# A change to a kernel

A Trainium2 kernel in raw Bass. Each change is traced through the code before it is run; then its result is given, and at the end why.

## The inputs

From the reference program:

~~~python
kernel_name = 'mk_gnn_resnorm_d4_gnn_r16_f676d5'
~~~

The reference program's inputs, by name, type and shape:

~~~text
x: float32 [6250, 16]
src: int32 [200000]
dst: int32 [200000]
edge_attr_16: float32 [200000, 16]
edge_weight: float32 [200000]
edge_weight1: float32 [200000, 1]
L1_gnn_W_msg: float32 [16, 256]
L1_gnn_b_msg: float32 [256]
L1_gnn_W_attn: float32 [16, 256]
L1_gnn_b_attn: float32 [256]
L2_gnn_W: float32 [16, 16]
L2_gnn_b: float32 [16]
L3_gnn_eps1: float32 []
L3_gnn_w1a: float32 [16, 16]
L3_gnn_b1a: float32 [16]
L3_gnn_w1b: float32 [16, 16]
L3_gnn_b1b: float32 [16]
L3_gnn_eps2: float32 []
L3_gnn_w2a: float32 [16, 16]
L3_gnn_b2a: float32 [16]
L3_gnn_w2b: float32 [16, 16]
L3_gnn_b2b: float32 [16]
~~~

## The kernel

This version passes the check below. Parts that the changes do not touch are left out, as marked.

~~~python
import concourse.bass as bass
from concourse import mybir
from contextlib import ExitStack
# ... lines 4 to 10 stand in the diff
NB = -(-(N + 1) // P)
# ... lines 12 to 17 stand in the diff
OOB = float(1 << 20)
POISON = 1e30
TINY = 1e-30
EPS = 1e-5
DC = 7
Q = 7
QW = Q * D
DW = DC * D
NCH = NB // DC
PB = 4
F = D + 1
FROM = (0, 6, 10)
NEW = (0, 6, 12, D)
# ... lines 31 to 37 stand in the diff
BF = mybir.dt.bfloat16
HF = mybir.dt.float16
I32 = mybir.dt.int32
# ... lines 41 to 43 left out
def gnn_program(nc, x, src_in, dst_in, ew_in, ew1_in, ef_in, att_w, ident, dense_w, biases, eps, out):
    es = ExitStack()
    def sb(name, shape, dt=FP):
        return es.enter_context(nc.sbuf_tensor(name, shape, dt))
    def sem(name):
        return es.enter_context(nc.semaphore(name))
    def ring(name):
        return [sem(f"{name}_{i}") for i in range(2)]
    def dram(name, shape):
        return nc.dram_tensor(name, shape, FP).ap()
    with es:
# ... lines 55 to 57 left out
        top_tab = dram("top_tab", (P * AG, DD))
        quot_tab = nc.dram_tensor("quot_tab", (K, P), HF).ap()
        src = nc.dram_tensor("src_sorted", (P, K), I32).ap()
        dst = nc.dram_tensor("dst_sorted", (P + 2, K), I32).ap()
        ew, ew1, ef = dram("ew_sorted", (P, K)), dram("ew1_sorted", (P, K)), dram("ef_sorted", (P, K * F))
        place_tab = dram("place_tab", (NN, 1))
        idm = sb("idm", [P, P])
        ones = sb("ones", [P, P])
        edgei = sb("edgei", [P, 3], I32)
# ... lines 67 to 86 stand in the diff
        place = sb("place", [P, NB])
        below = sb("below", [P, NB])
        lower = sb("lower", [P, P])
        loweri = sb("loweri", [P, P], I32)
        key = sb("key", [P, 2], I32)
        rec = sb("rec", [P, 2 + F])
# ... lines 93 to 100 stand in the diff
        mring = sb("mring", [P, 2, U])
        pring = sb("pring", [P, 2], I32)
        parts = sb("parts", [P, NB, 3, D], BF)
        amask = sb("amask", [P, R, Q])
# ... lines 105 to 108 left out
        aidx = sb("aidx", [P, 2, G], I32)
# ... lines 110 to 115 left out
        dbuf = sb("dbuf", [P, 2, G + 1, DD])
        wide_buf = sb("wide_buf", [P, (G + 1) * 2 * DD + 2 * G * DD])
        bbuf = wide_buf[:, 0:(G + 1) * 2 * DD].rearrange("p (g t c) -> p g t c", t=2, c=DD)
# ... lines 119 to 124 stand in the diff
        slices = amax[:].rearrange("p a g c -> p (a g c)")[:, 0:2 * K].rearrange("p (a k) -> p a k", a=2).bitcast(I32)
        dsti = slices[:, 0, :]
        dstf = wide_buf[:, 0:K + 2]
        srci = slices[:, 1, :]
        raw = dbuf[:].rearrange("p a g c -> p (a g c)")
        quot = raw[:, 0:R * P].bitcast(HF)[:, 0:2 * R * P].rearrange("p (a e) -> p a e", a=2)
        picked = raw[:, R * P:R * P + R * QW].rearrange("p (r q c) -> p r q c", q=Q, c=D)
        quotT = raw[:, 0:(K // DW) * P // 2].bitcast(HF).rearrange("p (c q) -> p c q", q=P)
        flat = st[:].rearrange("p a g c -> p (a g c)")
        hot = [t[:, 0:Q * R * P // 2].bitcast(BF).rearrange("p (m e) -> p m e", m=Q)
               for t in (wide_buf, flat)]
# ... lines 136 to 142 stand in the diff
                 + [z[:].rearrange("p a g c -> p (a g c)")[:, 0:SW]]]
        x0 = sb("x0", [P, NB, D])
        xa = sb("xa", [P, NB, D])
        xb = sb("xb", [P, NB, D])
        got = sb("got", [P, NB, D])
        nt = sb("nt", [P, NB, D])
# ... lines 149 to 155 stand in the diff
        st1 = sb("st1", [P, NB])
        st2 = sb("st2", [P, NB])
# ... lines 158 to 163 stand in the diff
        s_copy = sem("s_copy")
        s_part = sem("s_part")
        s_total = sem("s_total")
# ... lines 167 to 185 left out
        s_iota = sem("s_iota")
        s_chain = sem("s_chain")
        s_loop = sem("s_loop")
        s_diag = sem("s_diag")
        s_rows = sem("s_rows")
        s_pidx = ring("s_pidx")
# ... lines 192 to 197 stand in the diff
        s_tail = sem("s_tail")
        s_turn = sem("s_turn")
        s_car = sem("s_car")
        s_back = sem("s_back")
        s_lead = sem("s_lead")
        s_att = [sem(f"s_att{i}") for i in range(NCH)]
# ... lines 204 to 208 left out
        s_dcp = sem("s_dcp")
        s_dmm = sem("s_dmm")
        s_asked = sem("s_asked")
# ... lines 212 to 218 stand in the diff
        a_got = ring("a_got")
        a_z = ring("a_z")
        a_tr = ring("a_tr")
# ... lines 222 to 230 left out
        HALF = NG // 2
        AHALF = AG // 2
        block = es.enter_context(nc.Block())
        @block.sync
        def _(sp):
# ... lines 236 to 263 stand in the diff
                sp.wait_ge(q["hot"][0], done + 1)
                load_quot(2, 0)
                with sp.Fori(0, HALF - 2) as j:
                    round_(j, True, True)
                round_(HALF - 2, True, False)
                round_(HALF - 1, False, False)
# ... lines 270 to 273 left out
            def attention_moves(features):
                states = [table.rearrange("(p k) c -> p k c", p=P) for table in state_tab]
                tops = top_tab.rearrange("(p g) c -> p (g c)", p=P)
                def load(g, s):
                    sp.dma_start(aidx[:, s, :], src[:, bass.ds(g * G, G)]).then_inc(a_idx[s], 16)
                    sp.dma_start(efs[:, s, :], features[:, bass.ds(g * (G * F), G * F)]).then_inc(a_ef[s], 16)
                def load_after(j, s):
                    sp.wait_ge(a_z[s], j)
                    sp.sem_inc(s_sp, 1)
                    load(2 * j + s, s)
                def put_states(j, s):
                    sp.wait_ge(a_st[s], j + 1)
                    sp.sem_inc(s_sp, 1)
                    for t in range(2):
                        sp.dma_start(states[t][:, bass.ds((2 * j + s) * G, G), :],
                                     st[:, s, :, t * DD:(t + 1) * DD]).then_inc(a_put[s], 16)
                def put_top(j, s):
                    sp.wait_ge(a_d[s], j + 1)
                    sp.sem_inc(s_sp, 1)
                    sp.dma_start(tops[:, bass.ds((2 * j + s) * DD, DD)], smax[:, 0, :]).then_inc(a_top, 16)
                def round_(j, more):
                    for s in range(2):
                        if more:
                            load_after(j + 2, s)
                        put_states(j, s)
                        put_top(j + s, 1 - s)
# ... lines 300 to 310 left out
            def sort():
                with sp.Fori(1, P + 1) as r:
                    sp.dma_start(srci, dst_in[bass.ds(r, 1), :].rearrange("a k -> (a k)").partition_broadcast(P)).then_inc(q_row, 16)
                    sp.wait_ge(q_rowu, r)
                    sp.sem_inc(s_sp, 1)
                sp.wait_ge(q_place, 2)
                sp.dma_start(place_tab.rearrange("(p b) c -> p (b c)", p=P), place[:]).then_inc(q_placed, 16)
                with sp.Fori(0, K) as k:
# ... lines 319 to 325 left out
                    sp.sem_inc(q_load, 1)
                    sp.wait_ge(q_done, k + 1)
                    sp.sem_inc(s_sp, 1)
            for dest, source in ((src, src_in), (ew, ew_in), (dst, dst_in), (ew1, ew1_in)):
# ... lines 330 to 354 left out
        def _(pool):
            def rows_at(ap):
                return bass.IndirectOffsetOnAxis(ap=ap, axis=0)
            def gather(dest, table, idx):
                return pool.indirect_dma_start(dest, None, table, rows_at(idx))
            def scatter(table, idx, source, **kw):
                return pool.indirect_dma_start(table, rows_at(idx), source, None, **kw)
# ... lines 362 to 383 stand in the diff
                    pool.wait_ge(q["put"][s], 16 * (done + HALF))
                fixes = 2 * n if n == 0 else 2 * n + 5
                gather(lead[:], run_tab[n], fidx[:, 0:1]).then_inc(s_fixed, 16)
                pool.wait_ge(s_lead, n + (1 if n == 0 else 2))
                scatter(run_tab[n], fidx[:, 0:1], lead2[:]).then_inc(s_fixed, 16)
                pool.wait_ge(s_fixed, 16 * (fixes + 2))
                for b in range(NB):
                    gather(got[:, b, :], run_tab[n], endi[:, b:b + 1]).then_inc(s_node[n], 16)
            def attention():
                def fetch(j, s, first):
                    pool.wait_ge(a_idx[s], 16 * (j + 1))
                    if not first:
                        pool.wait_ge(a_z[s], j)
                    pool.sem_inc(s_pool, 1)
                    for k in range(G):
                        gather(hsrc[:, s, k, :], feat[1], aidx[:, s, k:k + 1]).then_inc(a_got[s], 16)
                for s in range(2):
                    fetch(0, s, True)
                with pool.Fori(1, AHALF) as j:
# ... lines 403 to 406 left out
                pool.wait_ge(a_top, 16 * AG)
                pool.wait_ge(s_tail, 2)
                for t in range(2):
                    gather(st[:, 0, 0, t * DD:(t + 1) * DD], state_tab[t], fidx[:, 0:1]).then_inc(s_fixed, 16)
                gather(smax[:, 0, :], top_tab, fidx[:, 1:2]).then_inc(s_fixed, 16)
                pool.wait_ge(s_lead, 2)
                for t in range(2):
                    scatter(state_tab[t], fidx[:, 0:1], st[:, 0, 1, t * DD:(t + 1) * DD]).then_inc(s_fixed, 16)
                pool.wait_ge(s_fixed, 16 * 7)
                for c in range(NCH):
                    if c >= len(nodes):
                        pool.wait_ge(s_attu, c - len(nodes) + 1)
                        pool.sem_inc(s_pool, 1)
                    for b in range(DC):
                        for t in range(2):
                            gather(nodes[c % len(nodes)][:, b, t, :], state_tab[t],
                                   endi[:, c * DC + b:c * DC + b + 1]).then_inc(s_att[c], 16)
            def one(table):
                return table.rearrange("p (k c) -> (p k) c", c=1)
            def sort():
                pool.iota(loweri[:], [[1, P]], base=0, channel_multiplier=-1).then_inc(q_place, 1)
                pool.wait_ge(q_placed, 16)
                with pool.Fori(0, K) as k:
                    pool.wait_ge(q_load, k + 1)
                    pool.sem_inc(s_pool, 1)
                    gather(got_place[:], place_tab, key[:, 0:1]).then_inc(q_got, 16)
                    pool.wait_ge(q_spot, k + 1)
                    pool.sem_inc(s_pool, 1)
                    scatter(one(src), spot[:, 0:1], key[:, 1:2]).then_inc(q_put[0], 16)
                    scatter(one(dst), spot[:, 1:2], key[:, 0:1]).then_inc(q_put[0], 16)
                    scatter(one(ew), spot[:, 0:1], rec[:, 0:1]).then_inc(q_put[1], 16)
                    scatter(one(ew1), spot[:, 0:1], rec[:, 1:2]).then_inc(q_put[1], 16)
                    scatter(ef.rearrange("p (k c) -> (p k) c", c=F), spot[:, 0:1], rec[:, 2:2 + F]).then_inc(q_put[2], 16)
                    scatter(place_tab, spot[:, 2:3], tcol[:, 3:4], bounds_check=NN - 1, oob_is_err=False).then_inc(q_put[2], 16)
                    for i in range(3):
                        pool.wait_ge(q_put[i], k * 32 + 32)
                        pool.sem_inc(s_pool, 1)
                    pool.sem_inc(q_done, 1)
# ... lines 445 to 453 stand in the diff
            pool.wait_ge(s_flag, 1)
            unsorted = pool.value_load(flag[0:1, 0:1], min_val=0, max_val=P * K)
            with pool.If(unsorted > 0):
# ... lines 457 to 465 left out
        def _(act):
# ... lines 467 to 471 left out
            def dense(i):
                act.wait_ge(s_dtr, i + 1)
                nc.scalar.activation(vT[0:DW, 0:PB, :], ps[0:DW, 0, 0:PB * P].rearrange("p (c q) -> p c q", q=P), ACT.Copy)
                nc.scalar.activation(vT[0:DW, PB:NCH, :], ps[0:DW, 1, 0:(NCH - PB) * P].rearrange("p (c q) -> p c q", q=P),
                                     ACT.Copy).then_inc(s_dcp, 1)
            def load_lists(src, dst, signal):
# ... lines 478 to 480 left out
                act.dma_start(srci, src).then_inc(signal, 16)
# ... lines 482 to 491 left out
            with act.If(unsorted > 0):
                act.wait_ge(q_done, K)
                load_lists(src, dst, q_again)
            act.end_ifs()
            act.wait_ge(s_quot, 3)
            act.dma_start(quot_tab.rearrange("(c r) q -> r c q", r=DW), quotT[0:DW]).then_inc(s_quots, 16)
            act.wait_ge(s_zero, 2)
            for i in range(5):
                for c in range(DC):
                    act.dma_start(bd[c * D:(c + 1) * D, i, c * D:(c + 1) * D], dense_w[i]).then_inc(s_w, 16)
            for i in range(D):
                c = sum(i >= start for start in NEW[1:3])
# ... lines 504 to 515 stand in the diff
                    dest[:, s, lo:hi, :].rearrange("p g (i o) -> p g i o", o=D),
                    ps[:, lo:hi, :].rearrange("p g (i t o) -> p g i t o", t=2, o=D)[:, :, :, which, :], ACT.Copy)
            def products(j, s, first):
                for k in range(G):
                    act.wait_ge(a_tr[s], j * G + k + 1)
                    nc.scalar.activation(zT[0:CW, (s * G + k) % 2, :], ps[0:CW, G, 0:3 * P], ACT.Copy).then_inc(a_trs[s], 1)
# ... lines 522 to 524 left out
                    if k == HG + 1 and not first:
# ... lines 526 to 539 left out
            with act.Fori(1, AHALF - 1) as j:
# ... lines 541 to 547 left out
            for c in range(NCH):
                acted[0] += 1
                act.wait_ge(s_asked, acted[0])
                nc.scalar.activation(dbuf[:, c % 2, 0:DC, :], nodes[c % len(nodes)][:, :, 0, :], ACT.Ln).then_inc(s_ln, 1)
# ... lines 552 to 561 stand in the diff
        @block.tensor
        def _(pe):
            def carry(i, tails):
                pe.wait_ge(s_tail, 1 + i)
                for c, tail in enumerate(tails):
                    w = tail.shape[1]
                    last = nc.tensor.transpose(ps[0:w, c // PB, (c % PB) * P:(c % PB + 1) * P], tail, idm[:])
                last.then_inc(s_turn, 1)
                pe.wait_ge(s_car, 1 + i)
                for c, tail in enumerate(tails):
                    w = tail.shape[1]
                    source = cT[:, c, :] if w == P else carryT[:]
                    last = nc.tensor.transpose(ps[:, 2 + c // PB, (c % PB) * P:(c % PB) * P + w], source, idm[0:w, 0:w])
                last.then_inc(s_back, 1)
            def dense(i, w, v):
                pe.wait_ge(s_din, i + 1)
                for c in range(NCH):
                    last = nc.tensor.transpose(ps[0:DW, c // PB, (c % PB) * P:(c % PB + 1) * P],
                                               v[:, c * DC:(c + 1) * DC, :].rearrange("p b c -> p (b c)"), idm[:])
                last.then_inc(s_dtr, 1)
                pe.wait_ge(s_dcp, i + 1)
                for c in range(NCH):
                    last = nc.tensor.matmul(ps[:, 2 + c // PB, (c % PB) * DW:(c % PB + 1) * DW], vT[0:DW, c, :], bd[0:DW, w, :],
                                            start=True, stop=True)
                last.then_inc(s_dmm, 1)
            def narrow_pass(n):
                q, done = narrow, n * HALF
                pe.wait_ge(s_parts, n + 1)
                def fetch(j, s, first):
# ... lines 591 to 604 stand in the diff
                with pe.Fori(1 if n == 0 else 0, HALF) as j:
                    for s in range(2):
                        fetch(j, s, False)
# ... lines 608 to 610 left out
            nc.tensor.matmul(ps[:, 5, 0:1], ones[:], fcol[:, 4:5], start=True, stop=True).then_inc(s_total, 1)
            pe.wait_ge(s_flag, 1)
            unsorted = pe.value_load(flag[0:1, 0:1], min_val=0, max_val=P * K)
            with pe.If(unsorted > 0):
                with pe.Fori(0, K) as k:
                    pe.wait_ge(q_diag, k + 1)
                    nc.tensor.matmul(ps[:, 5, 0:P], ones[:], diag[:, 0, :], start=True, stop=True).then_inc(q_all, 1)
            pe.end_ifs()
            pe.wait_ge(s_quot, 1)
            for c in range(K // DW):
                last = nc.tensor.transpose(ps[0:DW, c // PB, (c % PB) * P:(c % PB + 1) * P], quotf[:, c * DW:(c + 1) * DW], idm[:])
            last.then_inc(s_quot, 1)
            pe.wait_ge(s_diag, 1)
            nc.tensor.matmul(ps[:, 4, 0:3 * P], ones[:], diag[:].rearrange("p a q -> p (a q)"), start=True, stop=True).then_inc(s_rows, 1)
            tail = [run[:, 1, U - 1, :]]
            narrow_pass(0)
            carry(0, tail)
            pe.wait_ge(s_w, 16 * (5 * DC + D))
            def turn(j, s, k):
                for c in range(3):
                    last = nc.tensor.transpose(ps[0:CW, G, c * P:(c + 1) * P], z[:, s, k, FROM[c] * F:FROM[c] * F + CW], idm[:])
                last.then_inc(a_tr[s], 1)
            def group(j, s, old):
# ... lines 634 to 637 left out
                for k in range(G):
# ... lines 639 to 643 left out
                    for c in range(3):
                        w = (NEW[c + 1] - NEW[c]) * 2 * D
                        last = nc.tensor.matmul(ps[:, k, NEW[c] * 2 * D:NEW[c] * 2 * D + w],
                                                zT[0:CW, (s * G + k) % 2, c * P:(c + 1) * P], wsb[0:CW, c, 0:w], start=True, stop=True)
                    if k in (HG - 1, G - 1):
                        last.then_inc(a_mm[s], 1)
# ... lines 650 to 668 left out
        def _(dve):
# ... lines 670 to 672 left out
            def link(ins):
                chained[0] += 1
                ins.then_inc(s_chain, 1)
                dve.wait_ge(s_chain, chained[0])
# ... lines 677 to 679 left out
            def hold(ins):
                looped[0] += 1
                ins.then_inc(s_loop, 1)
                dve.wait_ge(s_loop, looped[0])
            def wide(ap):
                return ap.unsqueeze(2).to_broadcast([P, ap.shape[1], D])
            def everywhere(row):
                return row.unsqueeze(1).to_broadcast([P, NB, D])
            def tt(dest, a, b, op):
                return v.tensor_tensor(dest, a, b, op)
# ... lines 690 to 694 left out
            def split(features):
                link(v.tensor_copy(parts[:, :, 0, :], features[:]))
                link(tt(nt[:], features[:], parts[:, :, 0, :], ALU.subtract))
                link(v.tensor_copy(parts[:, :, 1, :], nt[:]))
                link(tt(nt[:], nt[:], parts[:, :, 1, :], ALU.subtract))
                v.tensor_copy(parts[:, :, 2, :], nt[:]).then_inc(s_parts, 1)
            def dst_list(after):
                after(v.tensor_copy(dstf[:, 1:K + 1], dsti))
                after(v.tensor_copy(edgef[:], edgei[:]))
                after(v.tensor_copy(dstf[:, 0:1], edgef[:, 0:1]))
                after(v.tensor_copy(dstf[:, K + 1:K + 2], edgef[:, 2:3]))
            def sort():
# ... lines 707 to 709 left out
                def after(ins):
                    sorted_[0] += 1
                    ins.then_inc(q_chain, 1)
                    dve.wait_ge(q_chain, sorted_[0])
# ... lines 714 to 716 left out
                after(v.tensor_copy(lower[:], loweri[:]))
                after(v.tensor_scalar(lower[:], lower[:], 0.0, None, ALU.is_lt))
                after(v.memset(place[:], 0.0))
                with dve.Fori(0, P) as r:
# ... lines 721 to 727 stand in the diff
                v.memset(tcol[:], 0.0).then_inc(q_place, 1)
                with dve.Fori(0, K) as k:
                    q_start()
                    dve.wait_ge(q_load, k + 1)
                    node, rank, equals, new, last = (tcol[:, c:c + 1] for c in range(5))
                    after(v.tensor_copy(node, key[:, 0:1]))
                    v.tensor_scalar(diag[:, 0, :], idm[:], node, None, ALU.mult).then_inc(q_diag, 1)
                    dve.wait_ge(q_all, k + 1)
                    after(v.tensor_scalar(diag[:, 1, :], ps[:, 5, 0:P], node, 0.0, ALU.is_equal, ALU.add, accum_out=equals))
                    after(tt(diag[:, 2, :], diag[:, 1, :], lower[:], ALU.mult))
                    after(v.tensor_reduce(rank, diag[:, 2, :], AX.X, ALU.add))
                    dve.wait_ge(q_got, k * 16 + 16)
                    after(tt(new, got_place[:], rank, ALU.add))
                    after(v.tensor_copy(spot[:, 0:1], new))
                    after(v.tensor_scalar(spot[:, 1:2], new, float(K), None, ALU.add))
                    after(tt(new, got_place[:], equals, ALU.add))
                    after(tt(last, equals, rank, ALU.subtract))
                    after(v.tensor_scalar(last, last, 1.5, OOB, ALU.is_gt, ALU.mult))
                    tt(spot[:, 2:3], last, node, ALU.add).then_inc(q_spot, 1)
# ... lines 747 to 749 left out
                dst_list(after)
            dve.wait_ge(s_list, 16 * 5)
            dve.wait_ge(s_iota, 5)
            link(v.tensor_copy(nid[:], nidi[:]))
            dst_list(link)
            link(tt(junk[:], dstf[:, 1:K + 1], dstf[:, 2:K + 2], ALU.is_gt))
            v.tensor_reduce(fcol[:, 4:5], junk[:], AX.X, ALU.add).then_inc(s_part, 1)
            dve.wait_ge(s_total, 1)
            v.tensor_copy(flag[:], ps[:, 5, 0:1]).then_inc(s_flag, 1)
# ... lines 759 to 764 left out
            link(v.tensor_copy(count[:], counti[:]))
            srcf, trial = quot_src, junk[:]
            link(v.tensor_copy(srcf, srci))
# ... lines 768 to 774 stand in the diff
            link(tt(quotf, quotf, over, ALU.subtract))
            v.scalar_tensor_tensor(rem[:], quotf, -float(Q), srcf, ALU.mult, ALU.add).then_inc(s_quot, 1)
            dve.wait_ge(s_quot, 2)
            for b in range(4):
                chunks = min(PB, K // DW - b * PB)
                last = v.tensor_copy(quotT[0:DW, b * PB:b * PB + chunks, :],
                                     ps[0:DW, b, 0:chunks * P].rearrange("p (c q) -> p c q", q=P))
            last.then_inc(s_quot, 1)
            first = dstf[:, 1:2]
            link(tt(fcol[:, 0:1], first, dstf[:, 0:1], ALU.is_equal))
            link(tt(fcol[:, 1:2], edgef[:, 0:1], edgef[:, 1:2], ALU.is_equal))
            link(tt(fcol[:, 1:2], fcol[:, 0:1], fcol[:, 1:2], ALU.mult))
            link(v.tensor_scalar(diag[:, 0, :], idm[:], first, None, ALU.mult))
            link(v.tensor_scalar(diag[:, 1, :], idm[:], fcol[:, 0:1], None, ALU.mult))
            v.tensor_scalar(diag[:, 2, :], idm[:], fcol[:, 1:2], None, ALU.mult).then_inc(s_diag, 1)
            dve.wait_ge(s_rows, 1)
# ... lines 791 to 798 stand in the diff
                v.tensor_copy(pring[:, s:s + 1], pidx[:, bass.ds(g, 1)]).then_inc(s_pidx[s], 1)
            for s in range(2):
                next_slice(s, s)
            split(x0)
            dve.wait_ge(s_quots, 16)
            link(tt(keep, dstf[:, 1:K + 1], dstf[:, 0:K], ALU.is_equal))
# ... lines 805 to 814 stand in the diff
                mask = neg if most else keep
# ... lines 816 to 838 stand in the diff
                        if more or s == 0:
                            one_hots(j + s, 1 - s, first and s == 0)
                        pick(j, s)
                        hold(v.tensor_copy(mring[:, s, :], mask[:, bass.ds(g * U, U)]))
# ... lines 843 to 850 stand in the diff
                        if not first:
                            dve.wait_ge(q["put"][s], 16 * (done + j))
                        for c in range(D):
                            last = v.tensor_tensor_scan(run[:, s, :, c], mring[:, s, :], values[:, s, :, c], run[:, 1 - s, U - 1, c:c + 1],
# ... lines 855 to 884 stand in the diff
                link(tt(tailT[:, 1:P], ps[0:D, 0, 0:P - 1], rows[0:D, CONT_NEG if most else CONT, 1:P], ALU.add if most else ALU.mult))
                v.tensor_tensor_scan(carryT[:], rows[0:D, BOTH_NEG if most else BOTH, :], tailT[:], 0.0,
                                     ALU.add if most else ALU.mult, ALU.max if most else ALU.add).then_inc(s_car, 1)
                dve.wait_ge(s_back, i + 1)
                dve.wait_ge(s_fixed, 16 * (2 * i + (1 if i == 0 else 4)))
                tt(lead2[:], lead[:], ps[:, 2, 0:D], ALU.max if most else ALU.add).then_inc(s_lead, 1)
                dve.wait_ge(s_node[n], 16 * NB)
            def layer_norm(dest, source):
                link(v.tensor_reduce(st1[:], source[:], AX.X, ALU.add))
                link(v.tensor_scalar(st1[:], st1[:], 1.0 / D, None, ALU.mult))
                link(tt(nt[:], source[:], wide(st1[:]), ALU.subtract))
# ... lines 896 to 900 left out
            def attention():
# ... lines 902 to 909 left out
                def outer(j, s, first=False):
                    dve.wait_ge(a_ef[s], 16 * (j + 1))
                    dve.wait_ge(a_got[s], (j + 1) * (16 * G))
                    if not first:
                        dve.wait_ge(a_tr[s], j * G)
                    tt(z[:, s].rearrange("p g (i f) -> p g i f", f=F),
                       efs[:, s].rearrange("p (g f) -> p g f", f=F).unsqueeze(2).to_broadcast([P, G, D, F]),
                       hsrc[:, s].unsqueeze(3).to_broadcast([P, G, D, F]), ALU.mult).then_inc(a_z[s], 1)
                def ring_copy(j, s):
                    return v.tensor_copy(aring[:, s], resets[:, :, bass.ds((2 * j + s) * G, G)])
# ... lines 920 to 986 left out
                for i in range(2 * G - 1):
                    last = maxima_turn(0, 0, i)
# ... lines 989 to 1012 left out
                for half in range(2):
# ... lines 1014 to 1019 left out
                    last = tt(ab[:, half, 1, :], m, c, ALU.subtract)
# ... lines 1021 to 1023 left out
                for t in range(4):
                    link(tt(tT[:, t, :], tT[:, t, :], ab[:, t % 2, 1, :], ALU.mult))
                    last = v.tensor_tensor_scan(cT[:, t, :], ab[:, t % 2, 0, :], tT[:, t, :], 0.0, ALU.mult, ALU.add)
                last.then_inc(s_car, 1)
                dve.wait_ge(s_back, 2)
                dve.wait_ge(s_fixed, 16 * 5)
                mine, done, w = st[:, 0, 0, :], st[:, 0, 1, :], bbuf[:, 0]
# ... lines 1031 to 1035 left out
                for t in range(2):
                    part = slice(t * DD, (t + 1) * DD)
# ... lines 1038 to 1042 left out
                def sums(c):
                    dve.wait_ge(s_att[c], 32 * DC)
# ... lines 1045 to 1060 left out
                dve.wait_ge(s_attu, NCH)
            products = [0]
            def dense(dest, ins, b, relu):
                ins.then_inc(s_din, 1)
                products[0] += 1
                dve.wait_ge(s_dmm, products[0])
                for half, (lo, hi) in enumerate(((0, PB * DC), (PB * DC, NB))):
                    link(tt(dest[:, lo:hi, :], ps[:, 2 + half, 0:(hi - lo) * D].rearrange("p (b c) -> p b c", c=D),
                            bias[:, b, :].unsqueeze(1).to_broadcast([P, hi - lo, D]), ALU.add))
                if relu:
                    link(v.tensor_scalar(dest[:], dest[:], 0.0, None, ALU.max))
# ... lines 1072 to 1074 left out
            layer_norm(xa, got).then_inc(s_feat, 1)
# ... lines 1076 to 1078 left out
            layer_norm(xb, got).then_inc(s_feat, 1)
# ... lines 1080 to 1115 left out
            tt(nt[:], got[:], wide(bad[:]), ALU.add).then_inc(s_feat, 1)
# ... lines 1117 to 1147 left out
~~~

## The check

Each version is built for the chip and then run in the instruction-level simulator with its race detector on. The run must end, and the outputs must be finite and agree with the reference within bounds. A version can fail by a data race, a semaphore race, a deadlock, NaN or inf, wrong values, a read of memory that it has not written, or a refusal by the build. The simulator fills memory that was never written with NaN and refuses most reads of bytes that still belong to an earlier tile.

## Change 1, to the kernel above

~~~diff
--- before.py
+++ after.py
@@ -4,7 +4,9 @@
 P = 128
 N, E, D = 6250, 200000, 16
 U = 28
-R = 14
+R = 16
+TB = 2
+RB = R // TB
 A = U - R
 G = 7
 K = -(-E // (P * 2 * U)) * 2 * U
@@ -12,6 +14,8 @@
 NN = P * NB
 NG = K // U
 AG = K // G
+SL = (NB + 1) // 2
+NS = 2 * SL
 DD = D * D
 TW = 2 * DD
 BIG = 1e38
@@ -31,7 +35,7 @@
 CF = 6
 CW = CF * F
 HG = 4
-assert NB % 2 == 1 and NB // 2 + 1 < NG // 2 and NB % DC == 0 and K % (2 * G) == 0 and NG >= NB and G * D == DW
+assert NB % 2 == 1 and SL < NG // 2 and NB % DC == 0 and K % (2 * G) == 0 and NG % 2 == 0 and G * D == DW and R % TB == 0
 CONT, BOTH, CONT_NEG, BOTH_NEG = range(4)
 assert NB == Q * Q and PB * QW <= 512 and R <= 4 * PB and K % DW == 0
 FP = mybir.dt.float32
@@ -67,20 +71,19 @@
         edgef = sb("edgef", [P, 3])
         resets = sb("resets", [P, 2, K])
         neg, keep = resets[:, 0, :], resets[:, 1, :]
-        nidi = sb("nidi", [P, NG + 2], I32)
-        nid = sb("nid", [P, NG + 2])
-        pidx = sb("pidx", [P, NG])
-        cle = sb("cle", [P, NG])
-        clt = sb("clt", [P, NG])
+        nidi = sb("nidi", [P, NS + 2], I32)
+        nid = sb("nid", [P, NS + 2])
+        node_id = nid[:, 1:NS]
+        pidx = sb("pidx", [P, NS])
+        cle = sb("cle", [P, NS])
         full = sb("full", [P, NB])
-        endf = sb("endf", [P, NB])
+        endf = sb("endf", [P, NS])
         endi = sb("endi", [P, NB], I32)
         counti = sb("counti", [P, 2, Q], I32)
         count = sb("count", [P, 2, Q])
         rem = sb("rem", [P, K], BF)
         fcol = sb("fcol", [P, 5])
         fidx = sb("fidx", [P, 3], I32)
-        diag = sb("diag", [P, 3, P])
         frow = sb("frow", [P, P])
         rows = sb("rows", [P, 4, P])
         flag = sb("flag", [P, 1], I32)
@@ -93,8 +96,8 @@
         got_place = sb("got_place", [P, 1])
         tcol = sb("tcol", [P, 6])
         spot = sb("spot", [P, 3], I32)
-        sidx = sb("sidx", [P, 2, U], I32)
-        wts = sb("wts", [P, 2, U])
+        sidx = sb("sidx", [P, K], I32)
+        cidx = sb("cidx", [P, 2, A], I32)
         msg = sb("msg", [P, 2, U, D])
         val = sb("val", [P, 2, U, D])
         run = sb("run", [P, 2, U, D])
@@ -119,6 +122,10 @@
         mbuf = wide_buf[:, (G + 1) * 2 * DD:].rearrange("p (a g c) -> p a g c", a=2, c=DD)
         amax = sb("amax", [P, 2, G, DD])
         smax = sb("smax", [P, G - 1, DD])
+        spare = smax[:].rearrange("p g c -> p (g c)")
+        vT = spare[:, 0:NCH * P].rearrange("p (c q) -> p c q", q=P)
+        diag = spare[:, NCH * P:(NCH + 3) * P].rearrange("p (a q) -> p a q", q=P)
+        wts = z[:].rearrange("p a g c -> p (a g c)")[:, 0:K]
         st = sb("st", [P, 2, G, TW])
         stt = sb("stt", [P, 2, DD])
         ab = sb("ab", [P, 2, 2, P])
@@ -136,7 +143,7 @@
         junk = sb("junk", [P, K])
         quotf = flat[:, 0:K]
         quot_src = flat[:, K:2 * K]
-        compared = flat[:, 0:NG * P].rearrange("p (b q) -> p b q", b=NG)
+        compared = flat[:, 0:NS * P].rearrange("p (b q) -> p b q", b=NS)
         SW = DC * 2 * DD
         nodes = [t.rearrange("p (b t c) -> p b t c", t=2, c=DD) for t in
                  [wide_buf[:, i * SW:(i + 1) * SW] for i in range(2)] + [flat[:, i * SW:(i + 1) * SW] for i in range(2)]
@@ -149,7 +156,6 @@
         nu = sb("nu", [P, NB, D])
         tT = nt[:].rearrange("p b c -> p (b c)")[:, 0:6 * P].rearrange("p (t q) -> p t q", q=P)
         cT = nu[:].rearrange("p b c -> p (b c)")[:, 0:6 * P].rearrange("p (t q) -> p t q", q=P)
-        vT = sb("vT", [P, NCH, P])
         bd = sb("bd", [P, 5, DW])
         bias = sb("bias", [P, 5, D])
         epsb = sb("epsb", [P, 2])
@@ -158,6 +164,7 @@
         st3 = sb("st3", [P, NB])
         bad = sb("bad", [P, NB])
         ps = es.enter_context(nc.psum_tensor("ps", [P, 8, 512], FP))
+        slot = [ps[:, 4 * s:4 * s + 4, :].rearrange("p b (t c) -> p (b t) c", c=P) for s in range(2)]
         s_list = sem("s_list")
         s_const = sem("s_const")
         s_zero = sem("s_zero")
@@ -192,6 +199,7 @@
         s_slice = ring("s_slice")
         s_pool = sem("s_pool")
         s_sp = sem("s_sp")
+        s_pe = sem("s_pe")
         s_idxr = sem("s_idxr")
         s_fixed = sem("s_fixed")
         s_node = [sem(f"s_node{i}") for i in range(4)]
@@ -212,7 +220,9 @@
         s_acted = sem("s_acted")
         s_ln = sem("s_ln")
         s_out = sem("s_out")
-        NARROW = ("idx", "w", "quot", "hot", "pick", "read", "got", "mul", "act", "run", "put")
+        s_sidx = sem("s_sidx")
+        s_wts = sem("s_wts")
+        NARROW = ("idx", "quot", "hot", "pick", "read", "got", "mul", "act", "run", "put")
         narrow = {k: ring(f"n_{k}") for k in NARROW}
         a_idx = ring("a_idx")
         a_ef = ring("a_ef")
@@ -236,28 +246,23 @@
             def narrow_pass(n):
                 q, done = narrow, n * HALF
                 table = run_tab[n].rearrange("(p k) c -> p (k c)", p=P)
-                def load(g, s):
-                    sp.dma_start(sidx[:, s, :], src[:, bass.ds(g * U, U)]).then_inc(q["idx"][s], 16)
-                    if n < 2:
-                        sp.dma_start(wts[:, s, :], (ew, ew1)[n][:, bass.ds(g * U, U)]).then_inc(q["w"][s], 16)
                 def load_quot(g, s):
                     sp.dma_start(quot[:, s, :], quot_tab.rearrange("k q -> (k q)")[bass.ds((g * U + A) * P, R * P)]
                                  .partition_broadcast(P)).then_inc(q["quot"][s], 16)
-                def round_(j, more, more_quot):
+                def round_(j, more_first, more_second):
                     for s in range(2):
                         sp.wait_ge(q["run"][s], done + j + 1)
                         sp.sem_inc(s_sp, 1)
                         sp.dma_start(table[:, bass.ds((2 * j + s) * (U * D), U * D)],
                                      run[:, s].rearrange("p u c -> p (u c)")).then_inc(q["put"][s], 16)
-                        if more:
-                            load(2 * j + 2 + s, s)
-                        if more_quot or (more and s == 0):
+                        if (more_first, more_second)[s]:
                             sp.wait_ge(q["hot"][1 - s], done + j + 1 + s)
                             sp.sem_inc(s_sp, 1)
                             load_quot(2 * j + 3 + s, 1 - s)
-                for s in range(2):
-                    load(s, s)
+                if n < 2:
+                    sp.dma_start(wts, (ew, ew1)[n]).then_inc(s_wts, 16)
                 if n == 0:
+                    sp.dma_start(sidx[:], src).then_inc(s_sidx, 16)
                     sp.wait_ge(s_quots, 16)
                 for s in range(2):
                     load_quot(s, s)
@@ -362,22 +367,31 @@
             def narrow_pass(n, table):
                 q, done = narrow, n * HALF
                 used = q["mul"] if n < 2 else q["run"]
-                def round_(j, first):
+                def round_(j, first, slice_):
                     for s in range(2):
-                        pool.wait_ge(q["idx"][s], 16 * (done + j + 1))
+                        pool.wait_ge(q["idx"][s], done + j + 1)
                         if not first:
                             pool.wait_ge(used[s], done + j)
                         pool.sem_inc(s_pool, 1)
                         for u in range(A):
-                            gather(msg[:, s, u, :], table, sidx[:, s, u:u + 1]).then_inc(q["got"][s], 16)
-                        if n == 0:
+                            blocks = u * RB // A
+                            if blocks:
+                                pool.wait_ge(q["pick"][s], (done + j) * RB + blocks)
+                                pool.sem_inc(s_pool, 1)
+                            gather(msg[:, s, u, :], table, cidx[:, s, u:u + 1]).then_inc(q["got"][s], 16)
+                        if slice_:
                             pool.wait_ge(s_pidx[s], j + 1)
                             pool.sem_inc(s_pool, 1)
                             gather(slices[:, s, :], dst, pring[:, s:s + 1]).then_inc(s_slice[s], 16)
                 if n == 0:
-                    round_(0, True)
-                with pool.Fori(1 if n == 0 else 0, HALF) as j:
-                    round_(j, False)
+                    round_(0, True, True)
+                    with pool.Fori(1, SL) as j:
+                        round_(j, False, True)
+                    with pool.Fori(SL, HALF) as j:
+                        round_(j, False, False)
+                else:
+                    with pool.Fori(0, HALF) as j:
+                        round_(j, False, False)
                 if n == 0:
                     pool.wait_ge(s_idxr, 1)
                 for s in range(2):
@@ -445,9 +459,9 @@
             pool.memset(bd[:], 0.0).then_inc(s_zero, 1)
             pool.memset(wsb[:], 0.0).then_inc(s_zero, 1)
             pool.memset(ones[:], 1.0).then_inc(s_zero, 1)
-            pool.iota(nidi[:, 0:NG], [[1, NG]], base=0, channel_multiplier=NB).then_inc(s_iota, 1)
-            pool.iota(nidi[:, NG:NG + 1], [[0, 1]], base=-1, channel_multiplier=K).then_inc(s_iota, 1)
-            pool.iota(nidi[:, NG + 1:NG + 2], [[0, 1]], base=-1, channel_multiplier=AG).then_inc(s_iota, 1)
+            pool.iota(nidi[:, 0:NS], [[1, NS]], base=-1, channel_multiplier=NB).then_inc(s_iota, 1)
+            pool.iota(nidi[:, NS:NS + 1], [[0, 1]], base=-1, channel_multiplier=K).then_inc(s_iota, 1)
+            pool.iota(nidi[:, NS + 1:NS + 2], [[0, 1]], base=-1, channel_multiplier=AG).then_inc(s_iota, 1)
             pool.iota(counti[:, 0, :], [[1, Q]], base=0, channel_multiplier=Q).then_inc(s_iota, 1)
             pool.iota(counti[:, 1, :], [[1, Q]], base=0, channel_multiplier=0).then_inc(s_iota, 1)
             pool.wait_ge(s_copy, 16 * 4)
@@ -504,12 +518,30 @@
                 act.dma_start(wsb[(i - FROM[c]) * F:(i - FROM[c] + 1) * F, c, (i - NEW[c]) * 2 * D:(i - NEW[c] + 1) * 2 * D],
                               att_w[:, i * 2 * D:(i + 1) * 2 * D]).then_inc(s_w, 16)
             q = narrow
-            def tanh_round(j):
+            def next_indices(g, s):
+                nc.scalar.activation(cidx[:, s, :], sidx[:, bass.ds(g * U, A)], ACT.Copy).then_inc(q["idx"][s], 1)
+            def index_round(n, j):
                 for s in range(2):
+                    act.wait_ge(q["got"][s], (n * HALF + j + 1) * (16 * A))
+                    next_indices(2 * j + 2 + s, s)
+            def index_pass(n):
+                for s in range(2):
+                    next_indices(s, s)
+                with act.Fori(0, HALF - 1) as j:
+                    index_round(n, j)
+            def tanh_round(j, more=True):
+                for s in range(2):
+                    if more:
+                        act.wait_ge(q["got"][s], (j + 1) * (16 * A))
+                        next_indices(2 * j + 2 + s, s)
                     act.wait_ge(q["mul"][s], j + 1)
                     nc.scalar.activation(val[:, s], val[:, s], ACT.Tanh).then_inc(q["act"][s], 1)
-            with act.Fori(0, HALF) as j:
+            act.wait_ge(s_sidx, 16)
+            for s in range(2):
+                next_indices(s, s)
+            with act.Fori(0, HALF - 1) as j:
                 tanh_round(j)
+            tanh_round(HALF - 1, False)
             asked(st3[:], st2[:], ACT.Sqrt)
             def copy_out(s, which, dest, lo, hi):
                 return nc.scalar.activation(
@@ -552,10 +584,13 @@
                 act.wait_ge(s_ln, c + 1)
                 nc.scalar.activation(dbuf[:, c % 2, 0:DC, :], dbuf[:, c % 2, 0:DC, :], ACT.Exp, scale=-1.0).then_inc(s_acted, 1)
             asked(st3[:], st2[:], ACT.Sqrt)
+            index_pass(1)
             dense(0)
             asked(st3[:], st2[:], ACT.Sqrt)
-            for i in range(1, 5):
-                dense(i)
+            for n in (2, 3):
+                index_pass(n)
+                dense(2 * n - 3)
+                dense(2 * n - 2)
             asked(nu[:], nt[:], ACT.Exp)
             asked(st2[:], st1[:], ACT.Ln)
             asked(st3[:], st2[:], ACT.Sqrt)
@@ -591,14 +626,16 @@
                     pe.wait_ge(q["hot"][s], done + j + 1)
                     if not first:
                         pe.wait_ge(q["read"][s], done + j)
-                    for t in range(R):
-                        for m in range(Q):
-                            for part in range(3):
-                                last = nc.tensor.matmul(
-                                    ps[:, 4 * s + t // PB, (t % PB) * QW:(t % PB + 1) * QW].rearrange("p (q c) -> p q c", c=D),
-                                    hot[s][:, m, t * P:(t + 1) * P], parts[:, m * Q:(m + 1) * Q, part, :],
-                                    start=m == 0 and part == 0, stop=m == Q - 1 and part == 2)
-                    last.then_inc(q["pick"][s], 1)
+                    pe.sem_inc(s_pe, 1)
+                    with pe.Fori(0, R // TB) as b:
+                        for i in range(TB):
+                            for m in range(Q):
+                                for part in range(3):
+                                    last = nc.tensor.matmul(
+                                        slot[s][:, bass.ds(b * TB + i, 1), 0:QW].rearrange("p a (q c) -> p (a q) c", c=D),
+                                        hot[s][:, m, bass.ds((b * TB + i) * P, P)], parts[:, m * Q:(m + 1) * Q, part, :],
+                                        start=m == 0 and part == 0, stop=m == Q - 1 and part == 2)
+                        last.then_inc(q["pick"][s], 1)
                 if n == 0:
                     for s in range(2):
                         fetch(0, s, True)
@@ -721,7 +758,7 @@
                     q_start()
                     dve.wait_ge(q_row, r * 16 + 16)
                     for b in range(NB):
-                        after(v.tensor_scalar(junk[:], srci, nid[:, b:b + 1], 0.0, ALU.is_lt, ALU.add, accum_out=below[:, b:b + 1]))
+                        after(v.tensor_scalar(junk[:], srci, node_id[:, b:b + 1], 0.0, ALU.is_lt, ALU.add, accum_out=below[:, b:b + 1]))
                     tt(place[:], place[:], below[:], ALU.add).then_inc(q_rowu, 1)
                     dve.wait_ge(q_rowu, r + 1)
                 dve.wait_ge(q_rowu, P)
@@ -768,7 +805,7 @@
             link(v.tensor_scalar(srci, srcf, 1.0 / Q, None, ALU.mult))
             link(v.tensor_copy(quotf, srci))
             link(v.scalar_tensor_tensor(trial, quotf, -float(Q), srcf, ALU.mult, ALU.add))
-            over = z[:].rearrange("p a g c -> p (a g c)")[:, 0:K]
+            over = wide_buf[:, 2 * K:3 * K]
             link(v.tensor_scalar(over, trial, Q - 0.5, None, ALU.is_gt))
             link(tt(quotf, quotf, over, ALU.add))
             link(v.tensor_scalar(over, trial, 0.0, None, ALU.is_lt))
@@ -791,8 +828,8 @@
             link(v.tensor_copy(frow[:], ps[:, 4, 0:P]))
             link(v.tensor_copy(rows[:, 0:2, :], ps[:, 4, P:3 * P].rearrange("p (a q) -> p a q", q=P)))
             link(v.tensor_scalar(rows[:, 2:4, :], rows[:, 0:2, :], 1.0, BIG, ALU.subtract, ALU.mult))
-            link(tt(compared, frow[:].unsqueeze(1).to_broadcast([P, NG, P]),
-                    nid[:, 0:NG].unsqueeze(2).to_broadcast([P, NG, P]), ALU.is_le))
+            link(tt(compared, frow[:].unsqueeze(1).to_broadcast([P, NS, P]),
+                    nid[:, 0:NS].unsqueeze(2).to_broadcast([P, NS, P]), ALU.is_le))
             link(v.tensor_reduce(pidx[:], compared, AX.X, ALU.add))
             link(v.tensor_scalar(pidx[:], pidx[:], 1.0, None, ALU.max))
             def next_slice(g, s):
@@ -805,10 +842,10 @@
             link(v.memset(keep[:, 0:1], 0.0))
             link(v.tensor_scalar(neg, keep, 1.0, BIG, ALU.subtract, ALU.mult))
             link(v.tensor_scalar(junk[:], dstf[:, 1:K + 1], first, 0.0, ALU.is_equal, ALU.add, accum_out=fcol[:, 2:3]))
-            link(tt(fidx[:, 0:1], fcol[:, 2:3], nid[:, NG:NG + 1], ALU.add))
+            link(tt(fidx[:, 0:1], fcol[:, 2:3], nid[:, NS:NS + 1], ALU.add))
             group_firsts = dstf[:, 1:K + 1].rearrange("p (g k) -> p g k", k=G)[:, :, 0]
             link(v.tensor_scalar(junk[:, 0:AG], group_firsts, first, 0.0, ALU.is_equal, ALU.add, accum_out=fcol[:, 3:4]))
-            link(tt(fidx[:, 1:2], fcol[:, 3:4], nid[:, NG + 1:NG + 2], ALU.add))
+            link(tt(fidx[:, 1:2], fcol[:, 3:4], nid[:, NS + 1:NS + 2], ALU.add))
             def narrow_pass(n):
                 q, done = narrow, n * HALF
                 most = n == 1
@@ -816,23 +853,19 @@
                 def one_hots(j, s, first):
                     dve.wait_ge(q["quot"][s], 16 * (done + j + 1))
                     if not first:
-                        dve.wait_ge(q["pick"][s], done + j)
+                        dve.wait_ge(q["pick"][s], (done + j) * RB)
                     for m in range(Q):
                         last = v.tensor_scalar(hot[s][:, m, :], quot[:, s, :], count[:, 0, m:m + 1], None, ALU.is_equal)
                     last.then_inc(q["hot"][s], 1)
                 def pick(j, s):
                     hold(tt(amask[:], rem[:, bass.ds((2 * j + s) * U + A, R)].unsqueeze(2).to_broadcast([P, R, Q]),
                             count[:, 1, :].unsqueeze(1).to_broadcast([P, R, Q]), ALU.is_equal))
-                    dve.wait_ge(q["pick"][s], done + j + 1)
-                    for b in range(-(-R // PB)):
-                        steps = min(PB, R - b * PB)
-                        last = tt(picked[:, b * PB:b * PB + steps],
-                                  ps[:, 4 * s + b, 0:steps * QW].rearrange("p (r q c) -> p r q c", q=Q, c=D),
-                                  amask[:, b * PB:b * PB + steps].unsqueeze(3).to_broadcast([P, steps, Q, D]), ALU.mult)
-                    last.then_inc(q["read"][s], 1)
+                    dve.wait_ge(q["pick"][s], (done + j + 1) * RB)
+                    tt(picked, slot[s][:, 0:R, 0:QW].rearrange("p r (q c) -> p r q c", c=D),
+                       amask[:].unsqueeze(3).to_broadcast([P, R, Q, D]), ALU.mult).then_inc(q["read"][s], 1)
                     dve.wait_ge(q["read"][s], done + j + 1)
                     hold(v.tensor_reduce(msg[:, s, A:U, :], picked.rearrange("p r q c -> p r c q"), AX.X, ALU.add))
-                def round_(j, more, first):
+                def round_(j, more, first, slice_=False, next_=False):
                     loop_start()
                     for s in range(2):
                         g = 2 * j + s
@@ -843,8 +876,7 @@
                         dve.wait_ge(q["got"][s], (done + j + 1) * (16 * A))
                         values = msg
                         if n < 2:
-                            dve.wait_ge(q["w"][s], 16 * (done + j + 1))
-                            tt(val[:, s], msg[:, s], wts[:, s, :].unsqueeze(2).to_broadcast([P, U, D]),
+                            tt(val[:, s], msg[:, s], wts[:, bass.ds(g * U, U)].unsqueeze(2).to_broadcast([P, U, D]),
                                ALU.mult).then_inc(q["mul"][s], 1)
                             values = val
                             dve.wait_ge(q["act"][s] if n == 0 else q["mul"][s], done + j + 1)
@@ -855,30 +887,34 @@
                                                         ALU.add if most else ALU.mult, ALU.max if most else ALU.add)
                         last.then_inc(q["run"][s], 1)
                         dve.wait_ge(q["run"][s], done + j + 1)
-                        if n == 0:
+                        if slice_:
                             dve.wait_ge(s_slice[s], 16 * (j + 1))
-                            node = nid[:, bass.ds(g, 1)]
-                            hold(v.tensor_scalar(junk[:], slices[:, s, :], node, 0.0, ALU.is_le, ALU.add,
+                            hold(v.tensor_scalar(junk[:], slices[:, s, :], nid[:, bass.ds(g, 1)], 0.0, ALU.is_le, ALU.add,
                                                  accum_out=cle[:, bass.ds(g, 1)]))
-                            hold(v.tensor_scalar(junk[:], slices[:, s, :], node, 0.0, ALU.is_lt, ALU.add,
-                                                 accum_out=clt[:, bass.ds(g, 1)]))
-                            if more:
+                            if next_:
                                 next_slice(g + 2, s)
+                if n < 2:
+                    dve.wait_ge(s_wts, 16 * (n + 1))
                 link(v.memset(run[:, 1, U - 1, :], 0.0))
                 one_hots(0, 0, n == 0)
                 if n == 0:
-                    round_(0, True, True)
-                with dve.Fori(1 if n == 0 else 0, HALF - 1) as j:
-                    round_(j, True, False)
+                    round_(0, True, True, True, True)
+                    with dve.Fori(1, SL - 1) as j:
+                        round_(j, True, False, True, True)
+                    round_(SL - 1, True, False, True)
+                    with dve.Fori(SL, HALF - 1) as j:
+                        round_(j, True, False)
+                else:
+                    with dve.Fori(0, HALF - 1) as j:
+                        round_(j, True, False)
                 round_(HALF - 1, False, False)
                 if n == 0:
-                    link(v.tensor_scalar(endf[:], pidx[:, 0:NB], -1.0, float(K), ALU.add, ALU.mult))
-                    link(tt(endf[:], endf[:], cle[:, 0:NB], ALU.add))
-                    link(v.tensor_scalar(endf[:], endf[:], -1.0, 0.0, ALU.add, ALU.max))
-                    link(tt(full[:], clt[:, 0:NB], cle[:, 0:NB], ALU.is_lt))
-                    link(v.tensor_scalar(st1[:], nid[:, 0:NB], float(N), None, ALU.is_ge))
+                    link(v.tensor_scalar(endf[:], pidx[:], -1.0, float(K), ALU.add, ALU.mult))
+                    link(tt(endf[:], endf[:], cle[:], ALU.add))
+                    link(tt(full[:], endf[:, 0:NB], endf[:, 1:NS], ALU.is_lt))
+                    link(v.tensor_scalar(st1[:], node_id, float(N), None, ALU.is_ge))
                     link(tt(full[:], full[:], st1[:], ALU.max))
-                    v.tensor_copy(endi[:], endf[:]).then_inc(s_idxr, 1)
+                    v.tensor_scalar(endi[:], endf[:, 1:NS], -1.0, 0.0, ALU.add, ALU.max).then_inc(s_idxr, 1)
                 i = 0 if n == 0 else n + 1
                 v.memset(tailT[:, 0:1], -BIG if most else 0.0).then_inc(s_tail, 1)
                 dve.wait_ge(s_turn, i + 1)
~~~

### Trace

1. Hunks in order.
- Constants: R 14→16, TB=2, RB=8, SL, NS, new assert.
- Buffers: nid/nidi/pidx/cle/endf resized; clt and `diag` dropped; sidx [P,K], new cidx; wts over z; vT and diag over smax; `compared` NS rows; `slot` views of PSUM.
- Semaphores: s_pe, s_sidx, s_wts added; ring "w" removed.
- SP: whole loads of wts and sidx; load_quot flags.
- Pool: gathers from cidx, paced by "pick"; slice gathers for SL rounds; iotas rebased.
- ACT: next_indices, index_pass, tanh_round.
- PE: nested Fori over blocks of two.
- DVE: node_id, `over` moved, pick in one instruction, slice rounds split, end positions derived differently.

2. Numbers. NB=49, K=1568, NG=56, HALF=28, SL=25, NS=50, A=12, DD=256, QW=112, NCH=7. The assert holds: 25<28, 49%7=0, 1568%14=0, 7·16=112, 16%2=0. `R <= 4 * PB` gives 16<=16.

3. Do the aliased regions fit? hot needs 7·16·128/2=7168 floats; wide_buf has 8·512+3584=7680 and flat exactly 7168. raw has 4096; quot takes 2048, picked ends at 2048+1792=3840. compared needs 6400 of 7168. spare has 1536; vT ends at 896, diag at 1280. `over` is wide_buf 3136..4703, clear of dstf, which ends at 1569. All fit.

4. Space per partition: sidx +6048, cidx +96, amask +56, endf +4; wts -224, vT -3584, diag -1536, nid and nidi -48, clt -224, pidx and cle -48. Net +540 bytes. The total cannot be formed, since declarations are left out; the growth is small.

5. Lifetimes of the aliases. diag is used by the sort, by the transposed rows and by `s_rows`; smax is first used in attention, behind pass 0. vT is written only in `dense`, which ACT reaches after the attention chunks, and the smax gather is covered by `pool.wait_ge(s_fixed, 16 * 7)` before any `s_att` gather. wts in z: at n=0 the only printed earlier z user, `over`, has left z. At n=1 does the DMA meet `nodes[4]`, which is z? SP's lines before pass 1 are left out. The existing load_quot at that same place writes raw, which is dbuf, used by the sums through chunk 6, later than chunk 4's z. Nothing printed shows a conflict.

6. s_wts: +16 per pass, the DVE waits 16 then 32. The second DMA follows SP's last `q["run"]` wait of pass 0, behind the first DVE wait. sidx is loaded once, and ACT waits `s_sidx` 16 before its first copy. Closed.

7. cidx hand-off. ACT increments idx[s] once before the loop, then for j=0..26: 28 per pass, matching `done + j + 1` up to 28. Overwriting for round j+1 waits got[s] at (j+1)·192, which is every gather issued, so cidx is free. The first copies of pass 1 overwrite slots read by round 27 of pass 0: `tanh_round(HALF - 1, False)` waits mul 28, which the DVE gives after got. Passes 2 and 3 begin after a dense, whose wait on `s_dtr` lies behind the previous DVE pass. This int32 copy on ScalarE goes through fp32 (the Trainium skill gives FP32 internal compute); the indices lie far below 2^24.

8. PE blocks. Each fetch adds 8 to pick[s]; one_hots waits (done+j)·8 and pick (done+j+1)·8. b=0 writes t=0,1; b=3 writes t=6,7; b=7 writes t=14,15, columns t·128..t·128+111, four slots to a bank, no crossing. Does `start` clear a neighbour? Groups in a bank run one after the other, and by the Trainium skill's PSUM page clearing touches only written-bits, so finished sums keep their data. The next fetch of the slot waits `q["read"][s]`, so the DVE's read has ended. s=0 holds banks 0-3, s=1 banks 4-7, so the engines stay in different banks.

9. Is the view legal? `"p a (q c) -> p (a q) c"` merges a of size 1, step 128, with q of step 16. A unit dimension adds no address, so the pattern is q, c; whether the builder's merge accepts the unit step is not shown. The offset b·2+i is a register expression, like the others with `bass.ds`. The stationary offset is whole bf16 rows. The Fori is nested inside a Fori on PE with two counters.

10. The DVE pick reads [P,16,7,16] across four banks in one instruction. The advanced-details page of the Trainium skill says one instruction may read multiple PSUM banks. Only one input is in PSUM, and columns 112..127 are not read. The PSUM input folds to two free dimensions, the mask to (r q), c.

11. Does pacing Pool by "pick" hang? blocks = u·8//12 runs 0,0,1,2,2,...,7. Round (0,0): hot[0] comes before the round, so PE proceeds. (0,1): hot[1] is made by the DVE at round 0, s=0, before it waits on got[0]. (1,0): one_hots(1,0) is done at round 0, s=1, before got[1]; it needs quot group 2, loaded behind hot[0]≥1. Group 3 is loaded after run[0]≥1 and hot[1]≥1, both earlier than one_hots(1,1). In general, hot for a step is made one step ahead of the got wait, so no cycle closes. ACT at (j,0) waits mul[0], which needs the gathers of j already allowed by idx. Last loads: round 26 takes only group 55, round 27 none.

12. Slices. Rounds 0..24 on Pool and DVE give g=0..49. next_slice: two initial, rounds 0..23 add up to g=49, so pidx[s] reaches 25, equal to the last Pool wait. Each slice is read under `hold` before its pring is replaced. DVE loops 1..23, 24, 25..26, 27 cover 28 rounds; Pool 0, 1..24, 25..27 too.

13. End positions. nid column i is 49p+i-1, so node_id (columns 1..49) equals the old numbering, and the sort sees the same ids. endf=(pidx-1)·K+cle is the count of destinations <= id; for id -1 the clamp gives row 1 and count 0. Node present: count(id-1)<count(id), equal to the old clt<cle. endi=max(count-1,0), exact below 2^24. cle has all 50 columns written. fidx takes column 50 and 51, the K and AG bases. Iota count stays 5.

14. Weights: `wts[:, bass.ds(g * U, U)]`, last 55·28+28=1568. quot offset ends at (1540+12+16)·128=1568·128. rem likewise ends at 1568. No overrun.

15. Weighing. Counts, hand-offs and aliases close in the printed lines. The riskiest new access is the paced gather through cidx, closed by ACT's wait on got, mul or `s_dtr` before each overwrite and by hot running one step ahead. Remaining doubt: the unit-dimension merge of a dynamic slice, 540 more bytes, and the unseen SP wait before pass 1. The forecast is a pass.

Verdict before the run: it passes the check (chance of passing: 80 in 100).

### Result

The version passed the check. It also gave the right result on a Trainium2 chip.

## Why change 1 passed

A near version failed with a data race:

~~~text
RaceCondition: Single-core race (core 0)
WRITE(z) without proper synchronization with prior op WRITE(z) that updates s_wts to 16, but this WRITE only waited on s_wts >= 0. The prior op is SDMA packets on HWDGE queue of SP (qSPDynamicHW) engines 0,1,2,3,4,5,6,7,8,9,10,11,12,13,14,15 (#4 on engine 0).
Prior Instruction I-116 :  SP DMACopy out=[dt.float32@z_set:[[3808, 128], [1, 1568]]] in=[dt.float32@ew_sorted_set:[[1568, 128], [1, 1568]]] queue=qSPDynamicHW mode=Copy oob_is_err=True cce_op=AluOpType.bypass single_packet=False ant_dge_precooked=True  update:S[s_wts]+=16
[cut]
~~~

From that version to this one:

~~~diff
--- before.py
+++ after.py
@@ -806,5 +806,5 @@
             link(v.tensor_copy(quotf, srci))
             link(v.scalar_tensor_tensor(trial, quotf, -float(Q), srcf, ALU.mult, ALU.add))
-            over = z[:].rearrange("p a g c -> p (a g c)")[:, 0:K]
+            over = wide_buf[:, 2 * K:3 * K]
             link(v.tensor_scalar(over, trial, Q - 0.5, None, ALU.is_gt))
             link(tt(quotf, quotf, over, ALU.add))
~~~

The change makes `wts` a view of the first K = 1568 floats of `z`, and SP starts `sp.dma_start(wts, (ew, ew1)[n]).then_inc(s_wts, 16)` for pass 0 ahead of its `s_quots` wait. The DVE waits on `s_wts` only inside `narrow_pass`, well after the quotient code. Nothing printed, then, orders a DVE write of `z` in the quotient code with that DMA; earlier SP lines are left out, but the message reports the missing order.

The line that keeps it right is `over = wide_buf[:, 2 * K:3 * K]`. It uses floats 3136 to 4703 of 7680, clear of `dstf` (0 to 1569). `hot[0]`, which also covers that range, is written by the same engine later, after linked operations.

The near version kept `over` in `z[...][:, 0:K]`, the same 1568 floats. Its message names the DMA from `ew_sorted` into `z` and a later WRITE(z) that waited only on `s_wts >= 0`. The second instruction is cut; it is likely the first `tensor_scalar` into `over`. Such an overlap could spoil weights or quotient corrections; on a chip this was not run.

The overlap comes from the code, the missing wait from the message. The Trainium skill's DMA page gives the rule: data has landed only once the full semaphore increment has arrived.

The trace in hindsight. The forecast was right. Step 5 decided it: "at n=0 the only printed earlier z user, `over`, has left z" is exactly the difference from the near version, and step 3 placed the new range correctly. No conclusion is false here, but step 12's list of DVE rounds is one short: "1..23, 24, 25..26, 27" is 27 rounds, and the 28th is round 0, from `round_(0, True, True, True, True)`.

Step 5 left the wait before the pass 1 weight load to unprinted SP lines; step 7's order for passes 2 and 3 leans partly on left-out DVE lines; step 9 left the unit-dimension merge to the builder; step 4 had no space total. The result settles that the view builds, the tiles fit and the detector found no race at that load. The chip also gave the right result.

To carry over. When a buffer filled by one early DMA is moved onto another tensor's bytes, list every earlier user of those bytes and check that each is ordered with the DMA or moved away; a wait placed only before the first read of the data does not protect an earlier scratch write.
